# A change to a kernel

A Trainium2 kernel in raw Bass. Each change is traced through the code before it is run; then its result is given, and at the end why.

## The inputs

The reference program's inputs, by name, type and shape:

~~~text
L0_attn_x: float32 [16, 256, 128]
L0_attn_Wq: float32 [128, 128]
L0_attn_bq: float32 [128]
L0_attn_Wl: float32 [128, 32]
L0_attn_bl: float32 [32]
L0_attn_Wk: float32 [32, 128]
L0_attn_bk: float32 [128]
L0_attn_Wv: float32 [32, 128]
L0_attn_bv: float32 [128]
L0_attn_Wo: float32 [128, 128]
L0_attn_bo: float32 [128]
L0_ffn_Wqkv: float32 [6, 128, 3072]
L0_ffn_q_scale: float32 [6, 64]
L0_ffn_k_scale: float32 [6, 64]
L0_ffn_Wo: float32 [6, 1024, 128]
L0_ffn_ln_g: float32 [6, 128]
L0_ffn_ln_b: float32 [6, 128]
L0_ffn_W1: float32 [6, 128, 682]
L0_ffn_b1: float32 [6, 682]
L0_ffn_W2: float32 [6, 341, 128]
L0_ffn_b2: float32 [6, 128]
L1_attn_in_proj_w: float32 [644, 128]
L1_attn_conv_w: float32 [384, 4]
L1_attn_conv_b: float32 [384]
L1_attn_init_states: float32 [4, 64, 64]
L1_attn_dt_bias: float32 [4]
L1_attn_A_log: float32 [4]
L1_attn_D: float32 [4]
L1_attn_norm_w: float32 [256]
L1_attn_out_proj_w: float32 [128, 256]
L1_ffn_wqkv: float32 [2, 128, 1536]
L1_ffn_q_scale: float32 [2, 64]
L1_ffn_k_scale: float32 [2, 64]
L1_ffn_wo: float32 [2, 512, 128]
L1_ffn_ln_g: float32 [2, 128]
L1_ffn_ln_b: float32 [2, 128]
L1_ffn_w1: float32 [2, 128, 682]
L1_ffn_b1: float32 [2, 682]
L1_ffn_w2: float32 [2, 341, 128]
L1_ffn_b2: float32 [2, 128]
~~~

## The kernel

This version passes the check below. Parts that the changes do not touch are left out, as marked.

~~~python
from contextlib import ExitStack
import concourse.bass as bass
from concourse import mybir
ALU = mybir.AluOpType
ACT = mybir.ActivationFunctionType
F32 = mybir.dt.float32
BF16 = mybir.dt.bfloat16
I32 = mybir.dt.int32
AX_X = mybir.AxisListType.X
P = 128
NCH = 8
B, S = 2, 256
T = B * S // P
HD = 64
PAD = 64
BLK = 64
HID = 341
NF = 3
FS = [P, P, HID - 2 * P]
CHUNK = 512
# ... lines 21 to 23 left out
M_HEADS, M_INNER, M_STATE, M_TAPS = 4, 256, 64, 4
M_Z, M_X, M_B, M_C, M_DT = 0, 256, 512, 576, 640
AT_WO, AT_X1, AT_SHIFT, AT_TURN, AT_NORM, AT_BACK, AT_XN, AT_FF, AT_W2, AT_XI = 3, 4, 5, 6, 7, 8, 9, 10, 13, 14
def known(v, k):
    return isinstance(v, int) and v == k
def below(v, k):
    return isinstance(v, int) and v < k
class Stage:
    def __init__(self, sem, a, tag, heads, window, layers, pre):
        self.H, self.W, self.LAYERS = heads, window, layers
        self.NK = window + BLK
        self.NQ = heads * HD // CHUNK
        self.J = 4 * self.NQ
# ... lines 37 to 39 left out
        self.QK = 2 * self.NQ
        self.wqkv, self.wo, self.w1, self.w2 = a[pre + "wqkv"], a[pre + "wo"], a[pre + "w1"], a[pre + "w2"]
        self.vec, self.rows, self.rot, self.mask = a[tag + "_vec"], a[tag + "_rows"], a[tag + "_rot"], a[tag + "_mask"]
# ... lines 43 to 55 left out
        self.proj_full = sem(f"{tag}_proj_full")
        self.sq_ready = sem(f"{tag}_sq_ready")
        self.sum_ready = sem(f"{tag}_sum_ready")
        self.rotated = sem(f"{tag}_rotated")
# ... lines 60 to 63 left out
        self.v_stored = sem(f"{tag}_v_stored")
# ... lines 65 to 74 left out
        self.ln_turned = sem(f"{tag}_ln_turned")
        self.ln_ready = sem(f"{tag}_ln_ready")
        self.ln_back = sem(f"{tag}_ln_back")
        self.xn_stored = sem(f"{tag}_xn_stored")
        self.a_full = sem(f"{tag}_a_full")
        self.g_full = sem(f"{tag}_g_full")
        self.gelu_ready = sem(f"{tag}_gelu_ready")
        self.hid_ready = sem(f"{tag}_hid_ready")
# ... lines 83 to 153 left out
        self.dve_step = sem("s_dve_step")
# ... lines 155 to 164 left out
        self.before = self.n
# ... lines 166 to 169 left out
def build(nc, a, out):
    ctx = ExitStack()
    with ctx:
        def sb(name, shape, dt=F32):
            return ctx.enter_context(nc.sbuf_tensor(name, shape, dt))
        def sem(name):
            return ctx.enter_context(nc.semaphore(name))
        BS = B * S
# ... lines 178 to 186 left out
        hT = sb("hT", [P, B, PAD + S])
        fT = sb("fT", [P, B, 1 + S])
        xnT = sb("xnT", [P, B * S])
        xin = sb("xin", [P, T, P])
        ln_h = sb("ln_h", [P, T, P])
# ... lines 192 to 196 left out
        proj = [ctx.enter_context(nc.psum_tensor(f"proj{i}", [P, CHUNK], F32)) for i in range(2)]
        turn = [ctx.enter_context(nc.psum_tensor(f"turn{i}", [P, CHUNK], F32)) for i in range(2)]
        sc = [ctx.enter_context(nc.psum_tensor(f"sc{i}", [P, CHUNK], F32)) for i in range(2)]
        ops = ctx.enter_context(nc.psum_tensor("ops", [P, CHUNK], F32))
        acc = ctx.enter_context(nc.psum_tensor("acc", [P, CHUNK], F32))
        NP_ = 4
        prob = [sb(f"prob{i}", [P, CHUNK]) for i in range(NP_)]
        probT = [sb(f"probT{i}", [P, CHUNK]) for i in range(2)]
# ... lines 205 to 214 left out
        rcs = sb("rcs", [P, 8 * CHUNK])
# ... lines 216 to 228 left out
        wqkv = sb("wqkv", [P, 3 * 16 * HD])
        wo = sb("wo", [P, 8, P])
        w1 = sb("w1", [P, 2 * HID])
        w2 = sb("w2", [P, NF, P])
        vec = sb("vec", [P, 9])
# ... lines 234 to 236 left out
        maskf = sb("maskf", [P, 2, BLK + 64])
        mask = sb("mask", [P, 2, CHUNK], BF16)
        sq = [part((15 - i) * BS, [CHUNK]) for i in range(2)]
        rc = [rcs[:, i * CHUNK:(i + 1) * CHUNK] for i in range(4)]
        rs = [rcs[:, (4 + i) * CHUNK:(5 + i) * CHUNK] for i in range(4)]
# ... lines 242 to 247 left out
        hid = part(10 * BS, [NF, BS])
# ... lines 249 to 282 left out
        def tile_of(t):
            return t // 2, slice(PAD + P * (t % 2), PAD + P * (t % 2) + P)
# ... lines 285 to 291 left out
        def _(sp):
# ... lines 293 to 308 left out
            def layers(c, consts):
                sp.dma_start(rot[:], c.rot).then_inc(consts, 16)
                sp.dma_start(maskf[:, :, 0:c.NK], c.mask).then_inc(consts, 16)
                inner = c.H * HD
                def load_rows(L):
                    sp.dma_start(rows[:], c.rows[L].rearrange("(o n) -> o n", o=1).to_broadcast([P, 4 * HD])).then_inc(c.w_rows, 16)
                def load_qkv(L):
                    sp.dma_start(wqkv[:, 0:3 * inner], c.wqkv[L]).then_inc(c.w_qkv, 16)
                def load_o(L):
                    sp.dma_start(wo[:, 0:c.H // 2, :], c.wo[L].rearrange("(c p) n -> p c n", p=P)).then_inc(c.w_o, 16)
                def load_ff(L):
                    sp.dma_start(w1[:], c.w1[L]).then_inc(c.w_1, 16)
                    sp.dma_start(w2[:, 0:2, :], c.w2[L, 0:2 * P, :].rearrange("(c p) n -> p c n", p=P)).then_inc(c.w_2, 16)
                    sp.dma_start(w2[0:FS[2], 2, :], c.w2[L, 2 * P:HID, :]).then_inc(c.w_2, 16)
                def load_vec(L):
                    sp.dma_start(vec[:], c.vec[L]).then_inc(c.w_vec, 16)
                for load in (load_rows, load_qkv, load_o, load_ff, load_vec):
                    load(0)
                with sp.Fori(1, c.LAYERS) as L:
# ... lines 328 to 330 left out
                    sp.wait_ge(c.proj_full, n * (T * c.J))
# ... lines 332 to 347 left out
        def _(pool):
            link = Chain(pool, s.pool_step)
            pool.memset(hT[:], 0.0).then_inc(s.zeroed, 1)
            pool.memset(fT[:], 0.0).then_inc(s.zeroed, 1)
# ... lines 352 to 358 left out
            def layers(c, consts):
                per = T * 2 * c.NQ
                pool.wait_ge(consts, 32)
                with pool.Fori(0, c.LAYERS) as L:
                    pool.wait_ge(c.w_rows, L * 16 + 16)
                    tables(c)
                    with pool.Fori(0, NCH) as ch:
                        n = L * NCH + ch
                        link.enter(n, per)
                        for t in range(T):
                            for m in range(2 * c.NQ):
                                k = t * 2 * c.NQ + m
                                i = k % 4
                                pool.wait_ge(c.rotated, n * per + k + 1)
# ... lines 373 to 394 left out
        def _(act):
# ... lines 396 to 399 left out
            with act.Fori(0, NCH) as ch:
                act.wait_ge(s.e_back, ch * 2 + 1)
                copy(xnT[:], turn[1][:]).then_inc(s.e_out, 1)
                act.wait_ge(s.a_q_full, ch + 1)
                act.activation(a_q, proj[0][:], ACT.Identity, bias=a_b[:, 0:1]).then_inc(s.a_q_st, 1)
                act.wait_ge(s.a_l_full, ch + 1)
                act.activation(a_lat, proj[1][0:LATENT, :], ACT.Identity, bias=a_b[0:LATENT, 3:4]).then_inc(s.a_l_st, 1)
                act.wait_ge(s.a_k_full, ch + 1)
                act.activation(a_k, sc[0][:], ACT.Identity, bias=a_b[:, 1:2]).then_inc(s.a_k_st, 1)
# ... lines 409 to 412 left out
                def a_pT(n):
                    act.wait_ge(s.a_pt, ch * 32 + n + 1)
                    if n >= 2:
                        act.wait_ge(s.a_o_full, ch * 32 + n - 1)
                    copy(probT[n % 2][:], turn[n % 2][:]).then_inc(s.a_pT_st, 1)
                def a_oT(t):
                    act.wait_ge(s.a_ot, ch * 4 + t + 1)
                    copy(oT[:, 0, t * P:(t + 1) * P], proj[t % 2][:, 0:P]).then_inc(s.a_oT_st, 1)
                for n in range(T * AG + 1):
                    if n < T * AG:
                        a_exp(n)
                    if n >= 1:
                        a_pT(n - 1)
                    if n >= AG + 3 and (n - 3) % AG == 0:
                        a_oT((n - 3) // AG - 1)
                a_oT(T - 1)
            def layers(c, before):
                QK = c.QK
                def shift(n):
                    if not known(n, 0):
                        act.wait_ge(c.proj_full, n * (T * c.J))
                    copy(hT[64:P, :, PAD + 1:PAD + S],
# ... lines 435 to 451 stand in the diff
                    src = turn[j % 2][:].rearrange("p (r t) -> p r t", t=P)
                    dst = kT[:, 4 * bank:4 * bank + 4, b, cols] if j % 2 else qT[:, 4 * bank:4 * bank + 4, t * P:(t + 1) * P]
                    copy(dst, src).then_inc(c.qk_stored, 1)
                def exp(u, t, g):
                    act.wait_ge(c.s_less_max, u * c.G + g + 1)
                    p = prob[(t * c.G + g) % NP_][:, 0:GH * c.NK]
                    act.activation(p, p, ACT.Exp).then_inc(c.p_ready, 1)
                def pT_store(u, t, g):
                    k = t * c.G + g
                    act.wait_ge(c.p_turned, u * c.G + g + 1)
                    if not (known(u, 0) and g < 2):
                        act.wait_ge(c.o_full, u * c.G + g - 1)
                    copy(probT[k % 2][0:c.NK, :], turn[g % 2][0:c.NK, :]).then_inc(c.pT_stored, 1)
                def oT_store(u, t):
                    for i in range(c.NO):
                        act.wait_ge(c.o_turned, u * c.NO + i + 1)
                        copy(oT[:, 4 * i:4 * i + 4, t * P:(t + 1) * P],
                             turn[i % 2][:].rearrange("p (r t) -> p r t", t=P)).then_inc(c.oT_stored, 1)
                def feed_forward(m, at):
                    if at == AT_SHIFT:
                        act.wait_ge(c.x1_ready, m + 1)
                        copy(fT[64:P, :, 2:1 + S],
                             x1[64:P, :].rearrange("p (b t) -> p b t", b=B)[:, :, 0:S - 1]).then_inc(c.h_bot2, 1)
# ... lines 475 to 481 stand in the diff
                        if i >= 2:
                            act.wait_ge(c.hid_ready, m * NF + i - 1)
                        act.activation(gg[i % 2][0:FS[i], :], turn[0][0:FS[i], :], ACT.Gelu,
                                       bias=vec[0:FS[i], 6 + i:7 + i]).then_inc(c.gelu_ready, 1)
                def body(n, last=False):
                    first = known(n, 0)
                    for t in range(T):
                        u = n * T + t
# ... lines 490 to 506 stand in the diff
                            if st >= c.G and nxt:
                                for j in range(c.NQ):
                                    qk_store(u + 1, (t + 1) % T, (st - c.G) * c.NQ + j)
                            if t == T - 2 and st == c.G + 1 and not last:
                                shift(n + 1)
                            if not first:
                                feed_forward(n - 1, at)
                act.wait_ge(s.x_ready, before)
# ... lines 515 to 521 stand in the diff
                body(0)
                with act.Fori(1, c.N - 1) as n:
                    body(n)
                body(c.N - 1, last=True)
                oT_store(c.N * T - 1, T - 1)
                for at in range(AT_XI + 1):
                    feed_forward(c.N - 1, at)
            act.wait_ge(s.zeroed, 3)
            act.wait_ge(s.ones_set, 3)
            layers(lb, NCH)
            act.wait_ge(s.m_in, 96)
            act.wait_ge(s.m_zeroed, 1)
            link(act.activation(m_eA[:], m_rows[:, 1, :], ACT.Exp))
            with act.Fori(0, NCH) as ch:
                link.enter(ch, 1)
                act.wait_ge(s.e_back, 2 * NCH + 2 * ch + 1)
                copy(xnT[:], turn[1][:]).then_inc(s.e_out, 1)
                act.wait_ge(s.m_nv_st, ch + 1)
                link(act.activation(m_e[:], m_nv[:], ACT.Exp))
                act.activation(m_e[:], m_e[:], ACT.Ln, bias=1.0).then_inc(s.m_ln, 1)
                for j in range(4):
                    rows_ = P if j < 2 else M_STATE
                    act.wait_ge(s.m_proj, ch * 4 + j + 1)
                    copy(m_cin[0:rows_, j, :, XP:XP + S],
                         (proj[0], proj[1], sc[0], sc[1])[j][0:rows_, :].rearrange("p (b t) -> p b t", b=B)).then_inc(s.m_cin_st, 1)
                for i in range(2):
                    act.wait_ge(s.m_zfull, ch * 2 + i + 1)
                    act.activation(m_z[:, 2 * i:2 * i + 2, :], proj[i][:].rearrange("p (u n) -> p u n", u=2),
                                   ACT.Silu).then_inc(s.m_z_st, 1)
                for j in range(4):
                    rows_ = P if j < 2 else M_STATE
                    act.wait_ge(s.m_conv, ch * 4 + j + 1)
                    act.activation(m_xc[0:rows_, j, :], m_cv[0:rows_, j, :], ACT.Silu,
                                   bias=m_cw[0:rows_, j, M_TAPS:M_TAPS + 1]).then_inc(s.m_xc_st, 1)
                act.wait_ge(s.m_cumf, ch + 1)
                act.activation(m_ecum[:], acc[:, 64:64 + T * M_HEADS], ACT.Exp).then_inc(s.m_ecum_st, 1)
                for n in range(B * M_HEADS):
# ... lines 559 to 561 left out
                    act.activation(m_L[n % 2], turn[n % 2][:, 0:3 * P], ACT.Exp).then_inc(s.m_L_st, 1)
                for t in range(T):
                    act.wait_ge(s.m_g, ch * 4 + t + 1)
                    act.activation(m_off[:, t, :], m_y[:, t, :], ACT.Square, accum_out=m_ss[:, t:t + 1]).then_inc(s.m_ssr, 1)
                for i in range(2):
                    act.wait_ge(s.m_yt, ch * 2 + i + 1)
                    act.activation(m_yT[:, i, :], turn[i][:], ACT.Copy, scale=m_nw[:, i:i + 1]).then_inc(s.m_yT_st, 1)
                link.leave(NCH)
            layers(ld, 2 * NCH)
            with act.Fori(0, NCH) as ch:
                act.wait_ge(s.fin_t, ch + 1)
                copy(out_sb[:], turn[0][:].rearrange("p (t d) -> p t d", d=P)).then_inc(s.fin_st, 1)
                act.wait_ge(s.out_done, 16 * ch + 16)
        @block.vector
        def _(dve):
# ... lines 577 to 586 left out
            def layer_norm(src):
                for t in range(T):
                    last = dve.bn_stats(ln_st[:, t, :], src[:, t * P:(t + 1) * P])
                link(last)
                even, odd = ln_st[:, :, 1], ln_st[:, :, 4]
                dve.tensor_tensor(ln_mv[:, 0, :], even, odd, ALU.add)
                dve.tensor_tensor(ln_mv[:, 1, :], even, odd, ALU.subtract)
                link(dve.tensor_tensor(ln_mv[:, 2, :], ln_st[:, :, 2], ln_st[:, :, 5], ALU.add))
                dve.tensor_scalar(ln_mv[:, 3, :], ln_mv[:, 0, :], 0.5, None, ALU.mult)
                dve.scalar_tensor_tensor(ln_mv[:, 4, :], ln_mv[:, 1, :], 0.25, ln_mv[:, 1, :], ALU.mult, ALU.mult)
                link(dve.tensor_scalar(ln_mv[:, 5, :], ln_mv[:, 2, :], 1.0 / P, 1e-5, ALU.mult, ALU.add))
                link(dve.tensor_tensor(nw_s[:, 0:T], ln_mv[:, 4, :], ln_mv[:, 5, :], ALU.add))
                rsqrt(nw_y[:, 0:T], nw_s[:, 0:T], nw_t[:, 0:T])
                for t in range(T):
                    last = dve.tensor_scalar(ln_h[:, t, :], src[:, t * P:(t + 1) * P], ln_mv[:, 3, t:t + 1], nw_y[:, t:t + 1],
                                             ALU.subtract, ALU.mult)
                return last
# ... lines 604 to 606 left out
            def finish(ch, norm):
# ... lines 608 to 610 left out
                layer_norm(turn[0][:]).then_inc(s.e_ready, 1)
                dve.wait_ge(s.e_back, norm)
                link(dve.tensor_scalar(xi_of(ch), turn[1][:], 1.0, None, ALU.mult))
                dve.sem_inc(s.x_ready, 1)
            FINISH = LN_STEPS + 1
            with dve.Fori(0, NCH) as ch:
                link.enter(ch, LN_STEPS + 1 + T * (A_HEADS // 2) + T + 1 + FINISH)
                dve.wait_ge(s.x_in, ch * 16 + 16)
                layer_norm(xin[:].rearrange("p t d -> p (t d)")).then_inc(s.e_ready, 1)
                dve.wait_ge(s.e_turned, ch * 2 + 1)
                link(dve.tensor_copy(xT[:], turn[0][:]))
# ... lines 622 to 626 left out
                for t in range(T):
                    dve.wait_ge(s.a_v_full, ch * 4 + t + 1)
                    dve.tensor_tensor(a_v[:, t, :, 0:A_HD],
                                      acc[:, t * P:(t + 1) * P].rearrange("p (h d) -> p h d", d=A_HD),
# ... lines 631 to 657 left out
                dve.wait_ge(s.a_acc, ch + 1)
                link(dve.scalar_tensor_tensor(xT[:], acc[:], a_b[:, 2:3], xT[:], ALU.add, ALU.add))
                finish(ch, 2 * ch + 2)
                link.leave(NCH)
            def layers(c, consts):
                QK = 2 * c.NQ
                dve.wait_ge(consts, 32)
                for i in range(2):
                    link(dve.tensor_copy(mask[:, i, 0:GH * c.NK].rearrange("p (h k) -> p h k", h=GH),
                                         maskf[:, i:i + 1, 0:c.NK].to_broadcast([P, GH, c.NK])))
                per = T * (1 + RSQRT) + T * c.G * 2 + LN_STEPS + NF + 1 + 1
                def shift(n):
                    if not known(n, 0):
                        dve.wait_ge(c.proj_full, n * (T * c.J))
                    dve.tensor_scalar(hT[0:64, :, PAD:PAD + S],
                                      xi_of(n % NCH)[0:64, :].rearrange("p (b t) -> p b t", b=B),
                                      1.0, None, ALU.mult).then_inc(c.h_top, 1)
                def rotate(u, t, j):
                    k = t * QK + j
                    dve.wait_ge(c.sq_ready, u * QK + j + 1)
                    dve.tensor_reduce(ssq[:, 8 * j:8 * j + 8], sq[k % 2].rearrange("p (h d) -> p h d", d=HD),
# ... lines 679 to 685 stand in the diff
                    dve.tensor_tensor(rc[k % 4].rearrange("p (h r d) -> p h r d", r=2, d=HD // 2), q, tab[0], ALU.mult)
                    dve.tensor_tensor(rs[k % 4].rearrange("p (h r d) -> p h r d", r=2, d=HD // 2), q[:, :, ::-1, :],
                                      tab[1], ALU.mult).then_inc(c.rotated, 1)
                def inverse_norms(u, t, early):
                    w = 8 * QK
                    dve.wait_ge(c.sum_ready, (u + 1) * QK)
                    link(dve.tensor_scalar(nw_s[:, 0:w], ssq[:, 0:w], 1e-24, None, ALU.max))
                    if not early:
                        dve.wait_ge(c.roped, (u - 1) * QK)
                    rsqrt(inv[t % 2][:, 0:w], nw_s[:, 0:w], nw_t[:, 0:w])
                    dve.sem_inc(c.inv_ready, 1)
                def less_max(u, t, g):
                    k = t * c.G + g
                    v = sc[g % 2][:, 0:GH * c.NK].rearrange("p (h k) -> p h k", h=GH)
                    dve.wait_ge(c.s_full, u * c.G + g + 1)
                    if not (known(u, 0) and g < 2):
                        dve.wait_ge(c.s_less_max, u * c.G + g - 1)
                    link(dve.tensor_reduce(nmax[k % 2][:], v, AX_X, ALU.max, negate=True))
                    if not below(u * c.G + g, NP_):
                        dve.wait_ge(c.p_turned, u * c.G + g - NP_ + 1)
                    dve.tensor_tensor(prob[k % NP_][:, 0:GH * c.NK].rearrange("p (h k) -> p h k", h=GH), v,
                                      nmax[k % 2][:].rearrange("p (h o) -> p h o", o=1).to_broadcast([P, GH, c.NK]),
                                      ALU.add).then_inc(c.s_less_max, 1)
                def normalise(u, t, g, early):
                    k = t * c.G + g
                    v = ops[:, 0:GH * (HD + 1)].rearrange("p (h d) -> p h d", d=HD + 1)
                    dve.wait_ge(c.o_full, u * c.G + g + 1)
                    if not (known(u, 0) and g < 2):
                        dve.wait_ge(c.o_ready, u * c.G + g - 1)
                    link(dve.reciprocal(rden[k % 2][:, 0:GH], v[:, :, HD]))
                    if g == 0 and not early:
                        dve.wait_ge(c.o_turned, (u - 1) * c.NO)
                    dst = o_tok[t % 2][:, 0:c.H * HD].rearrange("p (w j r d) -> p w r j d", j=GH, r=2, d=HD)[:, g // 2, g % 2]
                    dve.tensor_tensor(dst, v[:, :, 0:HD],
                                      rden[k % 2][:, 0:GH].rearrange("p (h o) -> p h o", o=1).to_broadcast([P, GH, HD]),
                                      ALU.mult).then_inc(c.o_ready, 1)
                def feed_forward(m, at):
                    if at == AT_X1:
                        dve.wait_ge(c.wo_full, m + 1)
                        link(dve.tensor_tensor(x1[:], acc[:], xi_of(m % NCH), ALU.add))
                        dve.sem_inc(c.x1_ready, 1)
                        dve.tensor_scalar(fT[0:64, :, 1:1 + S], x1[0:64, :].rearrange("p (b t) -> p b t", b=B),
# ... lines 728 to 740 stand in the diff
                        dve.wait_ge(c.w2_full, m + 1)
                        link(dve.scalar_tensor_tensor(xi_of(m % NCH), acc[:], vec[:, 2:3], x1[:], ALU.add, ALU.add))
                        dve.sem_inc(c.xi_ready, 1)
                def body(n, last=False):
                    first = known(n, 0)
                    for t in range(T):
                        u = n * T + t
                        nxt = t + 1 < T or not last
                        if t == T - 1 and nxt:
                            dve.wait_ge(c.tables, (n + 1) // NCH + 1)
                        for st in range(c.G + 2):
                            at = t * (c.G + 2) + st
# ... lines 753 to 761 stand in the diff
                            if t == T - 2 and st == c.G + 1 and not last:
                                shift(n + 1)
                            if not first:
                                feed_forward(n - 1, at)
                shift(0)
                dve.wait_ge(c.tables, 1)
                for j in range(QK):
                    rotate(0, 0, j)
                inverse_norms(0, 0, True)
                body(0)
                with dve.Fori(1, c.N - 1) as n:
                    link.enter(n - 1, per)
                    body(n)
                    link.leave(c.N - 2)
                body(c.N - 1, last=True)
                for at in range(AT_XI + 1):
                    feed_forward(c.N - 1, at)
            layers(lb, s.lb_c)
            dve.wait_ge(s.m_in, 96)
            with dve.Fori(0, NCH) as ch:
                link.enter(ch, 1 + LN_STEPS + 6 + 4 * M_TAPS + 2 + B + 2 * B + 2 * B + 1 + RSQRT + 1 + FINISH)
# ... lines 783 to 785 left out
                layer_norm(turn[0][:]).then_inc(s.e_ready, 1)
# ... lines 787 to 789 left out
                link(dve.tensor_tensor(m_v[:].rearrange("p (t h) -> p t h", h=M_HEADS),
                                       acc[:, 0:T * M_HEADS].rearrange("p (t h) -> p t h", h=M_HEADS),
# ... lines 792 to 818 left out
                for b in range(B):
                    dve.wait_ge(s.m_cbf, ch * 2 + b + 1)
                    link(dve.tensor_tensor(m_cb[:, b, :], proj[b][:, 0:3 * P], upper[:], ALU.mult))
# ... lines 822 to 838 left out
                for b in range(B):
                    dve.wait_ge(s.m_yf, ch * 8 + M_HEADS * (b + 1))
                    y = m_y[:, 2 * b:2 * b + 2, :]
                    link(dve.tensor_tensor(y, (ops, acc)[b][:].rearrange("p (t n) -> p t n", t=2), y, ALU.add))
# ... lines 843 to 851 left out
                link(dve.tensor_tensor(xT[:], acc[:], xT[:], ALU.add))
# ... lines 853 to 862 left out
        def _(pe):
            def mm(o, l, r, start=True, stop=True):
                return pe.matmul(o, l, r, start=start, stop=stop, skip_group_check=True)
            def turn_tiles(dst, src):
                for t in range(T):
                    last = pe.transpose(dst[:, t * P:(t + 1) * P], src(t), ident[:])
                return last
            def finish(done):
                pe.wait_ge(s.xT_ready, done)
                turn_tiles(turn[0], lambda t: xT[:, t * P:(t + 1) * P]).then_inc(s.e_turned, 1)
                pe.wait_ge(s.e_ready, 2 * done)
                turn_tiles(turn[1], lambda t: ln_h[:, t, :]).then_inc(s.e_back, 1)
            pe.wait_ge(s.c_in, 64)
            pe.wait_ge(s.a_in, 112)
            with pe.Fori(0, NCH) as ch:
                pe.wait_ge(s.x_in, ch * 16 + 16)
                turn_tiles(turn[0], lambda t: xin[:, t, :]).then_inc(s.e_turned, 1)
                pe.wait_ge(s.e_ready, ch * 2 + 1)
                turn_tiles(turn[1], lambda t: ln_h[:, t, :]).then_inc(s.e_back, 1)
                pe.wait_ge(s.e_out, ch + 1)
                mm(proj[0][:], a_wq[:], xnT[:]).then_inc(s.a_q_full, 1)
                mm(proj[1][0:LATENT, :], a_wl[:], xnT[:]).then_inc(s.a_l_full, 1)
                pe.wait_ge(s.a_l_st, ch + 1)
                mm(sc[0][:], a_wk[:], a_lat).then_inc(s.a_k_full, 1)
                for t in range(T):
                    last = mm(acc[:, t * P:(t + 1) * P], a_lat[:, t * P:(t + 1) * P], a_wv[:])
# ... lines 889 to 891 left out
                def a_scores(n):
# ... lines 893 to 896 left out
                    for i in range(2):
                        last = mm(sc[n % 2][:, i * S:(i + 1) * S], a_qm[:, 2 * g + i, t * P:(t + 1) * P],
                                  a_k[:, (t // 2) * S:(t // 2 + 1) * S])
                    last.then_inc(s.a_s_full, 1)
                def a_turn(n):
# ... lines 902 to 904 left out
                    for i in range(4):
                        last = pe.transpose(turn[n % 2][:, i * P:(i + 1) * P], prob[n % NP_][:, i * P:(i + 1) * P], ident[:])
                    last.then_inc(s.a_pt, 1)
                def a_values(n):
# ... lines 909 to 914 left out
                    for i in range(2):
                        h = 2 * g + i
                        for u in range(2):
                            last = mm(ops[:, h * (A_HD + 1):(h + 1) * (A_HD + 1)],
# ... lines 919 to 921 left out
                def a_out_turn(t):
                    pe.wait_ge(s.a_o, ch * 4 + t + 1)
                    pe.transpose(proj[t % 2][:, 0:P], o_tok[t % 2][:, 0:P], ident[:]).then_inc(s.a_ot, 1)
                def a_out(t):
                    pe.wait_ge(s.a_oT_st, ch * 4 + t + 1)
                    return mm(acc[:, t * P:(t + 1) * P], a_wo[:], oT[:, 0, t * P:(t + 1) * P])
                for n in range(T * AG + 2):
                    if n < T * AG:
                        a_scores(n)
                    if 1 <= n <= T * AG:
                        a_turn(n - 1)
                    if n >= 2:
                        a_values(n - 2)
                    if n >= AG + 3 and (n - 3) % AG == 0:
                        a_out_turn((n - 3) // AG - 1)
                    if n >= AG + 5 and (n - 5) % AG == 0:
                        a_out((n - 5) // AG - 1)
                a_out_turn(T - 1)
                a_out(T - 1).then_inc(s.a_acc, 1)
                finish(ch + 1)
                pe.wait_ge(s.x_ready, ch + 1)
            def layers(c):
                QK = c.QK
                inner = c.H * HD
                turn_free = [None, None]
                def take_turn(i, sem_, value):
# ... lines 948 to 971 stand in the diff
                    for i in range(4):
                        last = pe.transpose(turn[j % 2][:, i * P:(i + 1) * P], rc[(t * QK + j) % 4][:, i * P:(i + 1) * P], ident[:])
                    last.then_inc(c.qk_turned, 1)
                def scores(u, t, g):
                    if not (known(u, 0) and g < 2):
                        pe.wait_ge(c.s_less_max, u * c.G + g - 1)
                    if g == 0:
                        pe.wait_ge(c.qk_stored, (u + 1) * QK)
                    mm(sc[g % 2][:, 0:GH * c.NK], identb[:], mask[:, t % 2, 0:GH * c.NK], stop=False)
                    b, cols = tile_of(t)
                    for j in range(GH):
                        h = head_of(g, j)
                        r = slice(HD * (h % 2), HD * (h % 2) + HD)
                        for blk in range(2):
                            first = cols.start + BLK * blk - c.W
                            last = mm(sc[g % 2][BLK * blk:BLK * (blk + 1), j * c.NK:(j + 1) * c.NK],
                                      qT[r, h // 2, t * P + BLK * blk:t * P + BLK * (blk + 1)],
                                      kT[r, h // 2, b, first:first + c.NK], start=False)
                    last.then_inc(c.s_full, 1)
                def turn_p(u, t, g):
                    pe.wait_ge(c.p_ready, u * c.G + g + 1)
                    take_turn(g % 2, c.pT_stored, u * c.G + g + 1)
                    for j in range(GH):
                        last = pe.transpose(turn[g % 2][0:c.NK, j * P:(j + 1) * P],
                                            prob[(t * c.G + g) % NP_][:, j * c.NK:(j + 1) * c.NK], ident[:])
                    last.then_inc(c.p_turned, 1)
                def values(u, t, g):
                    pe.wait_ge(c.pT_stored, u * c.G + g + 1)
                    if g == 0:
                        pe.wait_ge(c.v_stored, (u + 1) * QK)
                    if not (known(u, 0) and g == 0):
                        pe.wait_ge(c.o_ready, u * c.G + g)
                    for j in range(GH):
                        h = head_of(g, j)
                        for blk in range(2):
                            last = mm(ops[BLK * blk:BLK * (blk + 1), j * (HD + 1):(j + 1) * (HD + 1)],
                                      probT[(t * c.G + g) % 2][0:c.NK, j * P + BLK * blk:j * P + BLK * (blk + 1)],
                                      vb[t % 2][0:c.NK, blk, h, :])
                    last.then_inc(c.o_full, 1)
                def turn_o(u, t):
                    pe.wait_ge(c.o_ready, (u + 1) * c.G)
                    for i in range(c.NO):
                        take_turn(i % 2, c.oT_stored, u * c.NO + i + 1)
                        for r in range(4):
                            last = pe.transpose(turn[i % 2][:, r * P:(r + 1) * P],
                                                o_tok[t % 2][:, (4 * i + r) * P:(4 * i + r + 1) * P], ident[:])
                        last.then_inc(c.o_turned, 1)
                def feed_forward(m, at):
                    if at == AT_WO:
                        pe.wait_ge(c.oT_stored, (m + 1) * T * c.NO)
                        pe.wait_ge(c.w_o, (m // NCH) * 16 + 16)
                        if not known(m, 0):
                            pe.wait_ge(c.xi_ready, m)
                        for r in range(c.H // 2):
                            last = mm(acc[:], wo[:, r, :], oT[:, r, :], start=(r == 0), stop=(r == c.H // 2 - 1))
                        last.then_inc(c.wo_full, 1)
# ... lines 1028 to 1047 stand in the diff
                            pe.wait_ge(c.hid_ready, m * NF + i + 1)
                            last = mm(acc[:], w2[0:FS[i], i, :], hid[0:FS[i], i, :], start=(i == 0), stop=(i == NF - 1))
                        last.then_inc(c.w2_full, 1)
                def body(n, last=False):
                    first = known(n, 0)
                    turn_free[0], turn_free[1] = (c.qk_stored, n * (T * QK) + QK - 1), (c.qk_stored, n * (T * QK) + QK)
                    for t in range(T):
                        u = n * T + t
                        nxt = t + 1 < T or not last
                        if t == T - 1 and nxt:
                            pe.wait_ge(c.w_qkv, ((n + 1) // NCH) * 16 + 16)
                            pe.wait_ge(c.h_top, n + 2)
                            pe.wait_ge(c.h_bot, n + 2)
                        for st in range(c.G + 2):
# ... lines 1062 to 1073 stand in the diff
                                    turn_qk(u + 1, (t + 1) % T, (st - c.G) * c.NQ + j)
                            if st >= 2:
                                values(u, t, st - 2)
                            if not first:
                                feed_forward(n - 1, at)
# ... lines 1079 to 1086 stand in the diff
                with pe.Fori(1, c.N - 1) as n:
                    body(n)
                body(c.N - 1, last=True)
                turn_o(c.N * T - 1, T - 1)
                for at in range(AT_XI + 1):
                    feed_forward(c.N - 1, at)
            pe.wait_ge(s.identb_ready, 1)
            layers(lb)
            pe.wait_ge(s.m_in, 96)
            with pe.Fori(0, NCH) as ch:
                pe.wait_ge(s.m_x, ch + 1)
                turn_tiles(turn[0], lambda t: xT[:, t * P:(t + 1) * P]).then_inc(s.e_turned, 1)
                pe.wait_ge(s.e_ready, 2 * NCH + 2 * ch + 1)
                turn_tiles(turn[1], lambda t: ln_h[:, t, :]).then_inc(s.e_back, 1)
                pe.wait_ge(s.e_out, NCH + ch + 1)
                for t in range(T):
                    last = mm(acc[:, t * M_HEADS:(t + 1) * M_HEADS], xnT[:, t * P:(t + 1) * P], m_win[:, M_DT:M_DT + M_HEADS])
                last.then_inc(s.m_dtf, 1)
                for bank, lo, n in ((proj[0], M_X, P), (proj[1], M_X + P, P), (sc[0], M_B, M_STATE), (sc[1], M_C, M_STATE)):
                    mm(bank[0:n, :], m_win[:, lo:lo + n], xnT[:]).then_inc(s.m_proj, 1)
                for i in range(2):
                    pe.wait_ge(s.m_cin_st, ch * 4 + i + 1)
                    for u in range(2):
                        t = 2 * i + u
                        last = mm(proj[i][:, u * M_INNER:(u + 1) * M_INNER], xnT[:, t * P:(t + 1) * P], m_win[:, M_Z:M_Z + M_INNER])
# ... lines 1112 to 1114 left out
                for t in range(T):
                    av = [m_a[:, u * M_HEADS:(u + 1) * M_HEADS] for u in range(T)]
                    o = acc[:, 64 + t * M_HEADS:64 + (t + 1) * M_HEADS]
                    if t % 2:
                        mm(o, ONE, av[t - 1], stop=False)
                    last = mm(o, U, av[t], start=(t % 2 == 0))
                last.then_inc(s.m_cumf, 1)
                def segments(n):
# ... lines 1123 to 1127 left out
                    o = turn[n % 2]
                    mm(o[:, 0:P], am[0], U)
                    mm(o[:, P:2 * P], am[1], U)
                    mm(o[:, 2 * P:3 * P], am[0], ONE, stop=False)
                    mm(o[:, 2 * P:3 * P], m_ab[:, b * M_HEADS + h, :], U, start=False).then_inc(s.m_df, 1)
# ... lines 1133 to 1146 left out
                for b in range(B):
                    for i, (ku, qu) in enumerate(((0, 0), (1, 1), (0, 1))):
                        last = mm(proj[b][:, i * P:(i + 1) * P], m_xc[0:M_STATE, 2, (2 * b + ku) * P:(2 * b + ku + 1) * P],
                                  m_xc[0:M_STATE, 3, (2 * b + qu) * P:(2 * b + qu + 1) * P])
                    last.then_inc(s.m_cbf, 1)
                for b in range(B):
                    pe.wait_ge(s.m_xdt_st, ch * 2 + b + 1)
                    for u in range(2):
                        last = mm(sc[b][:, u * M_INNER:(u + 1) * M_INNER], m_xc[0:M_STATE, 3, (2 * b + u) * P:(2 * b + u + 1) * P],
# ... lines 1156 to 1158 left out
                for n in range(B * M_HEADS):
# ... lines 1160 to 1163 left out
                    y = (ops, acc)[b]
                    M = m_M[n % 2]
                    xh = [m_xdt[:, 2 * b + u, h * HD:(h + 1) * HD] for u in range(2)]
                    mm(y[:, h * HD:(h + 1) * HD], M[:, 0:P], xh[0])
                    mm(y[:, M_INNER + h * HD:M_INNER + (h + 1) * HD], M[:, 2 * P:3 * P], xh[0], stop=False)
                    mm(y[:, M_INNER + h * HD:M_INNER + (h + 1) * HD], M[:, P:2 * P], xh[1], start=False).then_inc(s.m_yf, 1)
                pe.wait_ge(s.m_L_st, ch * 8 + B * M_HEADS)
                pe.wait_ge(s.m_yn, ch * 4 + T)
                for j in range(2):
                    for t in range(T):
                        last = pe.transpose(turn[j][:, t * P:(t + 1) * P], m_y[:, t, j * P:(j + 1) * P], ident[:])
                    last.then_inc(s.m_yt, 1)
                for j in range(2):
                    pe.wait_ge(s.m_yT_st, ch * 2 + j + 1)
                    last = mm(acc[:], m_wout[:, j, :], m_yT[:, j, :], start=(j == 0), stop=(j == 1))
# ... lines 1179 to 1181 left out
            with pe.Fori(0, NCH) as ch:
                pe.wait_ge(s.fin_x, ch + 1)
                turn_tiles(turn[0], lambda t: xT[:, t * P:(t + 1) * P]).then_inc(s.fin_t, 1)
                pe.wait_ge(s.fin_st, ch + 1)
def _rotary(np, window, n, head):
# ... lines 1187 to 1191 left out
    scale = base[None, :] ** ((np.arange(n, dtype=f) - n // 2) / f(window // 2))[:, None]
    scale = np.concatenate([scale, scale], -1)
    sign = np.concatenate([-np.ones(head // 2, f), np.ones(head // 2, f)])[None, :]
    cos, sin = np.cos(freq), np.sin(freq) * sign
    t = np.concatenate([cos * scale * f(8.0), sin * scale * f(8.0), cos / scale, sin / scale], -1).astype(f)
    return np.ascontiguousarray(t.reshape(n // 128, 128, 4 * head).transpose(1, 0, 2))
def _masks(np, window):
# ... lines 1199 to 1201 left out
    first = band | ((j < 0) & (np.arange(128)[:, None] < 64))
    return np.ascontiguousarray(np.stack([np.where(first, -1e30, 0.0), np.where(band, -1e30, 0.0)], 1).astype(np.float32))
def kernel(**inputs):
# ... lines 1205 to 1214 left out
    cols = np.zeros((128, 4), f)
    for i, n in enumerate(("bq", "bk", "bo")):
        cols[:, i] = inputs["L0_attn_" + n]
    cols[0:32, 3] = inputs["L0_attn_bl"]
    put("a_cols", cols)
# ... lines 1220 to 1225 left out
    for tag, pre, ins, names, window, heads in (
            ("lb", "L0f_", "L0_ffn_", ("Wqkv", "Wo", "W1", "W2"), 32, 16),
            ("ld", "L1f_", "L1_ffn_", ("wqkv", "wo", "w1", "w2"), 64, 8)):
        for n, m in zip(("wqkv", "wo", "w1", "w2"), names):
# ... lines 1230 to 1251 left out
    w, bias = np.asarray(inputs["L1_attn_conv_w"]), np.asarray(inputs["L1_attn_conv_b"])
    for j, (lo, n) in enumerate(((0, 128), (128, 128), (256, 64), (320, 64))):
        cw[0:n, j, 0:4] = w[lo:lo + n]
        cw[0:n, j, 4] = bias[lo:lo + n]
# ... lines 1256 to 1265 left out
~~~

## The check

Each version is built for the chip and then run in the instruction-level simulator with its race detector on. The run must end, and the outputs must be finite and agree with the reference within bounds. A version can fail by a data race, a semaphore race, a deadlock, NaN or inf, wrong values, a read of memory that it has not written, or a refusal by the build. The simulator fills memory that was never written with NaN and refuses most reads of bytes that still belong to an earlier tile.

## Change 1, to the kernel above

~~~diff
--- before.py
+++ after.py
@@ -435,17 +435,17 @@
                          xi_of(n % NCH)[64:P, :].rearrange("p (b t) -> p b t", b=B)[:, :, 0:S - 1]).then_inc(c.h_bot, 1)
                 def squares(u, t, j):
                     k = t * QK + j
-                    act.wait_ge(c.proj_full, u * c.J + j + 1)
+                    act.wait_ge(c.proj_full, u * c.J + 2 * j + 1)
                     if not (known(u, 0) and j < 2):
                         act.wait_ge(c.sum_ready, u * QK + j - 1)
-                    act.activation(sq[k % 2], proj[j % 2][:], ACT.Square).then_inc(c.sq_ready, 1)
+                    act.activation(sq[k % 2], proj[0][:], ACT.Square).then_inc(c.sq_ready, 1)
                 def v_store(u, t, j, early):
-                    act.wait_ge(c.proj_full, u * c.J + QK + j + 1)
+                    act.wait_ge(c.proj_full, u * c.J + 2 * j + 2)
                     if not early:
                         act.wait_ge(c.o_full, (u - 1) * c.G)
                     blk, bank = j // c.NQ, j % c.NQ
                     copy(vb[t % 2][0:c.NK, blk, 8 * bank:8 * bank + 8, 0:HD],
-                         proj[j % 2][0:c.NK, :].rearrange("p (h d) -> p h d", d=HD)).then_inc(c.v_stored, 1)
+                         proj[1][0:c.NK, :].rearrange("p (h d) -> p h d", d=HD)).then_inc(c.v_stored, 1)
                 def qk_store(u, t, j):
                     act.wait_ge(c.qk_turned, u * QK + j + 1)
                     bank, b, cols = j // 2, t // 2, tile_of(t)[1]
@@ -475,7 +475,7 @@
                     if at == AT_XN:
                         act.wait_ge(c.w_vec, (m // NCH) * 16 + 16)
                         act.wait_ge(c.ln_back, m + 1)
-                        act.activation(xnT[:], turn[1][:], ACT.Identity, bias=vec[:, 1:2], scale=vec[:, 0:1]).then_inc(c.xn_stored, 1)
+                        act.activation(xnT[:], acc[:], ACT.Identity, bias=vec[:, 1:2], scale=vec[:, 0:1]).then_inc(c.xn_stored, 1)
                     if AT_FF <= at < AT_FF + NF:
                         i = at - AT_FF
                         act.wait_ge(c.g_full, m * NF + i + 1)
@@ -490,17 +490,14 @@
                         nxt = t + 1 < T or not last
                         for st in range(c.G + 2):
                             at = t * (c.G + 2) + st
-                            if nxt:
-                                for j in range(2 * st, min(2 * st + 2, c.J)):
-                                    if j < QK:
-                                        squares(u + 1, (t + 1) % T, j)
-                                    else:
-                                        v_store(u + 1, (t + 1) % T, j - QK, first and t == 0)
+                            if nxt and st < QK:
+                                squares(u + 1, (t + 1) % T, st)
+                                v_store(u + 1, (t + 1) % T, st, first and t == 0)
                             if st < c.G:
                                 exp(u, t, st)
                             if 1 <= st <= c.G:
                                 pT_store(u, t, st - 1)
-                            if st == 1 and not (first and t == 0):
+                            if st == 2 and not (first and t == 0):
                                 if t == 1 and not first:
                                     act.wait_ge(c.wo_full, n)
                                 oT_store(u - 1, (t - 1) % T)
@@ -515,7 +512,6 @@
                 shift(0)
                 for j in range(QK):
                     squares(0, 0, j)
-                for j in range(QK):
                     v_store(0, 0, j, True)
                 for j in range(QK):
                     qk_store(0, 0, j)
@@ -679,7 +675,7 @@
                                       AX_X, ALU.add).then_inc(c.sum_ready, 1)
                     if not known(u, 0) and (QK == 4 or not known(u, 1)):
                         dve.wait_ge(c.qk_turned, u * QK + j - 3)
-                    q = proj[j % 2][:].rearrange("p (h r d) -> p h r d", r=2, d=HD // 2)
+                    q = proj[0][:].rearrange("p (h r d) -> p h r d", r=2, d=HD // 2)
                     kind = 2 * HD * (j % 2)
                     tab = [rots[:, t % 2:t % 2 + 1, kind + i * HD:kind + (i + 1) * HD].rearrange("p o (r d) -> p o r d", r=2)
                            .to_broadcast([P, 8, 2, HD // 2]) for i in range(2)]
@@ -728,13 +724,13 @@
                                           1.0, None, ALU.mult).then_inc(c.h_top2, 1)
                     if at == AT_NORM:
                         dve.wait_ge(c.ln_turned, m + 1)
-                        layer_norm(turn[0][:]).then_inc(c.ln_ready, 1)
+                        layer_norm(acc[:]).then_inc(c.ln_ready, 1)
                     if AT_FF <= at < AT_FF + NF:
                         i = at - AT_FF
                         dve.wait_ge(c.w_vec, (m // NCH) * 16 + 16)
                         dve.wait_ge(c.a_full, m * NF + i + 1)
                         dve.wait_ge(c.gelu_ready, m * NF + i + 1)
-                        link(dve.scalar_tensor_tensor(hid[0:FS[i], i, :], turn[1][0:FS[i], :], vec[0:FS[i], 3 + i:4 + i],
+                        link(dve.scalar_tensor_tensor(hid[0:FS[i], i, :], acc[0:FS[i], :], vec[0:FS[i], 3 + i:4 + i],
                                                       gg[i % 2][0:FS[i], :], ALU.add, ALU.mult))
                         dve.sem_inc(c.hid_ready, 1)
                     if at == AT_XI:
@@ -753,9 +749,9 @@
                             if st < c.G:
                                 less_max(u, t, st)
                             if nxt:
-                                for j in range(2 * st, min(2 * st + 2, QK)):
-                                    rotate(u + 1, (t + 1) % T, j)
-                                if st == c.NQ - 1:
+                                if st < QK:
+                                    rotate(u + 1, (t + 1) % T, st)
+                                if st == QK - 1:
                                     inverse_norms(u + 1, (t + 1) % T, first and t == 0)
                             if st >= 2:
                                 normalise(u, t, st - 2, first and t < 2)
@@ -948,24 +944,20 @@
                     if turn_free[i] is not None:
                         pe.wait_ge(*turn_free[i])
                     turn_free[i] = (sem_, value)
-                def project(u, t, j):
-                    if j >= 2:
-                        i = j - 2
-                        if i < QK:
-                            pe.wait_ge(c.rotated, u * QK + i + 1)
-                        else:
-                            pe.wait_ge(c.v_stored, u * QK + i - QK + 1)
-                    elif not known(u, 0):
-                        pe.wait_ge(c.v_stored, u * QK + j - 1)
+                def project_qk(u, t, j):
+                    if not (known(u, 0) and j == 0):
+                        pe.wait_ge(c.rotated, u * QK + j)
                     b, cols = tile_of(t)
-                    if j < QK:
-                        o = (j % 2) * inner + (j // 2) * CHUNK
-                        mm(proj[j % 2][:], hT[:, b, cols], wqkv[:, o:o + CHUNK]).then_inc(c.proj_full, 1)
-                    else:
-                        blk, bank = (j - QK) // c.NQ, (j - QK) % c.NQ
-                        first = cols.start + BLK * blk - c.W
-                        o = 2 * inner + bank * CHUNK
-                        mm(proj[j % 2][0:c.NK, :], hT[:, b, first:first + c.NK], wqkv[:, o:o + CHUNK]).then_inc(c.proj_full, 1)
+                    o = (j % 2) * inner + (j // 2) * CHUNK
+                    mm(proj[0][:], hT[:, b, cols], wqkv[:, o:o + CHUNK]).then_inc(c.proj_full, 1)
+                def project_v(u, t, j):
+                    if not (known(u, 0) and j == 0):
+                        pe.wait_ge(c.v_stored, u * QK + j)
+                    b, cols = tile_of(t)
+                    blk, bank = j // c.NQ, j % c.NQ
+                    first = cols.start + BLK * blk - c.W
+                    o = 2 * inner + bank * CHUNK
+                    mm(proj[1][0:c.NK, :], hT[:, b, first:first + c.NK], wqkv[:, o:o + CHUNK]).then_inc(c.proj_full, 1)
                 def turn_qk(u, t, j):
                     pe.wait_ge(c.roped, u * QK + j + 1)
                     take_turn(j % 2, c.qk_stored, u * QK + j + 1)
@@ -1028,20 +1020,19 @@
                     if at == AT_TURN:
                         pe.wait_ge(c.h_top2, m + 1)
                         pe.wait_ge(c.h_bot2, m + 1)
-                        take_turn(0, c.ln_ready, m + 1)
-                        turn_tiles(turn[0], lambda t: fT[:, t // 2, 1 + P * (t % 2):1 + P * (t % 2) + P]).then_inc(c.ln_turned, 1)
+                        turn_tiles(acc, lambda t: fT[:, t // 2, 1 + P * (t % 2):1 + P * (t % 2) + P]).then_inc(c.ln_turned, 1)
                     if at == AT_BACK:
                         pe.wait_ge(c.ln_ready, m + 1)
-                        take_turn(1, c.xn_stored, m + 1)
-                        turn_tiles(turn[1], lambda t: ln_h[:, t, :]).then_inc(c.ln_back, 1)
+                        turn_tiles(acc, lambda t: ln_h[:, t, :]).then_inc(c.ln_back, 1)
                     if AT_FF <= at < AT_FF + NF:
                         i = at - AT_FF
                         pe.wait_ge(c.w_1, (m // NCH) * 16 + 16)
                         pe.wait_ge(c.xn_stored, m + 1)
                         take_turn(0, c.gelu_ready, m * NF + i + 1)
                         mm(turn[0][0:FS[i], :], w1[:, HID + i * P:HID + i * P + FS[i]], xnT[:]).then_inc(c.g_full, 1)
-                        take_turn(1, c.hid_ready, m * NF + i + 1)
-                        mm(turn[1][0:FS[i], :], w1[:, i * P:i * P + FS[i]], xnT[:]).then_inc(c.a_full, 1)
+                        if i > 0:
+                            pe.wait_ge(c.hid_ready, m * NF + i)
+                        mm(acc[0:FS[i], :], w1[:, i * P:i * P + FS[i]], xnT[:]).then_inc(c.a_full, 1)
                     if at == AT_W2:
                         pe.wait_ge(c.w_2, (m // NCH) * 32 + 32)
                         for i in range(NF):
@@ -1062,12 +1053,12 @@
                             at = t * (c.G + 2) + st
                             if st < c.G:
                                 scores(u, t, st)
-                            if nxt:
-                                for j in range(2 * st, min(2 * st + 2, c.J)):
-                                    project(u + 1, (t + 1) % T, j)
+                            if nxt and st < QK:
+                                project_qk(u + 1, (t + 1) % T, st)
+                                project_v(u + 1, (t + 1) % T, st)
                             if 1 <= st <= c.G:
                                 turn_p(u, t, st - 1)
-                            if st == 1 and not (first and t == 0):
+                            if st == 2 and not (first and t == 0):
                                 turn_o(u - 1, (t - 1) % T)
                             if st >= c.G and nxt:
                                 for j in range(c.NQ):
@@ -1079,8 +1070,9 @@
                 pe.wait_ge(c.w_qkv, 16)
                 pe.wait_ge(c.h_top, 1)
                 pe.wait_ge(c.h_bot, 1)
-                for j in range(c.J):
-                    project(0, 0, j)
+                for j in range(QK):
+                    project_qk(0, 0, j)
+                    project_v(0, 0, j)
                 for j in range(QK):
                     turn_qk(0, 0, j)
                 body(0)
~~~

### Trace

1. Hunks in diff order.
- ACT `squares`/`v_store`: q/k squares always read `proj[0]`, v copies always read `proj[1]`; `proj_full` thresholds become `2*j+1` and `2*j+2`.
- ACT `AT_XN`: reads `acc` in place of `turn[1]`.
- ACT `body`: one square and one v copy per `st < QK`; `oT_store` moves from st 1 to st 2. In the prologue both calls share one loop.
- DVE `rotate`: reads `proj[0]`. `AT_NORM` normalises from `acc`; the `AT_FF` product reads `acc`.
- DVE `body`: one rotate per `st < QK`, `inverse_norms` at `st == QK - 1`.
- PE `project` splits into `project_qk` (bank `proj[0]`) and `project_v` (bank `proj[1]`).
- PE `feed_forward`: `AT_TURN`, `AT_BACK` and the `a_full` matmul write `acc`; three `take_turn` calls go, and a `hid_ready` wait for `i > 0` comes.
- PE `body` and prologue: interleaved projections, `turn_o` at st 2.

2. Counting `proj_full`. For stage lb, NQ = 16*64/512 = 2, QK = 4, J = 8; for ld, NQ = 1, QK = 2, J = 4. PE issues qk0, v0, qk1, v1, so tile u adds 2*QK = J. Square j waits u*J+2j+1, which is its own matmul; v copy j waits u*J+2j+2, also its own. `shift(n+1)` waits (n+1)*T*J, and all of tile T-1 is projected by st = QK-1 of t = T-2. The counts agree.

3. Is `proj[0]` overwritten too early? `project_qk` j waits `rotated >= u*QK + j`, which is reached only after rotate j-1's second product, the last reader of that bank. ACT's square came before it through `sq_ready`. For `proj[1]`, `v_stored >= u*QK + j` means v copy j-1 finished. At j = 0 of u = 1 the values are 4 and 4, all of tile 0. Both banks are guarded.

4. Does the prologue stall? PE: qk0, v0, then qk1 waits `rotated` 1. ACT: square 0, v copy 0, square 1; DVE's rotate 0 needs only `sq_ready` 1. At j = 2 the square waits `sum_ready` 1, given by rotate 0. `inverse_norms` follows all four rotates and precedes `body(0)`, as `turn_qk` needs. No cycle arises.

5. Steady loop, lb (G = 4 if `c.G` is heads/4; its definition is left out, though `head_of` grouping and the stage length fit). At st 1 PE waits `rotated >= (u+1)*4+1`, from DVE st 0, fed by ACT st 0. `v_store` waits `o_full >= u*G`, which the previous tile's last `values` supplies. Rotate's `qk_turned` threshold at j = 3 is (u+1)*4, all turned in the previous tile. `turn_o` at st 2 waits `o_ready >= u*G`, from the previous tile's `normalise`; ACT copies at its own st 2 after `pT_store`, matching PE's order. `AT_WO` is at = 3, after st 2 of t = 0, so `oT_stored` can reach (m+1)*T*NO. At t = 1 the copy waits `wo_full >= n`, which is m+1. These orders hold for ld also, where `turn_o` at st 2 precedes `turn_qk` on PE and `oT_store` precedes `qk_store` on ACT.

6. Now `acc`, which carries the entire feed-forward chain. `AT_WO` writes it; DVE reads it in `link(dve.tensor_tensor(x1[:], acc[:], ...))`, and `h_top2` is raised later on DVE. `AT_TURN` waits `h_top2 >= m+1`, so the x1 read is over. `AT_NORM` ends with `ln_ready`, attached to the last of four reads; `AT_BACK` waits it. ACT reads in `AT_XN` and raises `xn_stored`; FF i = 0 waits `xn_stored >= m+1` before `mm(acc[0:FS[i], :], ...)`. Up to that point each reuse is closed.

7. FF i = 1 waits `hid_ready >= m*3+1`, so DVE has read product 0. FF i = 2 waits m*3+2, so product 1 is read. What protects product 2's input, `acc[0:85]`, from the next writer? The next writer is `AT_W2`, i = 0:
`pe.wait_ge(c.hid_ready, m * NF + i + 1)` then `mm(acc[:], w2[0:FS[i], i, :], ..., start=(i == 0), ...)`.
At i = 0, m = 0 the threshold is 1, already met before FF i = 1 was even issued. The reader is DVE's `scalar_tensor_tensor(hid[0:FS[i], i, :], acc[0:FS[i], :], ...)` with i = 2, which raises `hid_ready` to 3 only afterwards. PE asks for 3 only at W2's i = 2, two matmuls too late. The `w_2` wait concerns a weight load.

8. Might some PE wait between at = 12 and at = 13 cover it indirectly? In lb, at 12 is t = 2, st 0 and at 13 is st 1. At st 1 PE runs `scores(u,t,1)`, waiting `s_less_max >= u*G`, an earlier value; `project_qk` 1, waiting rotate 0, which DVE issues at st 0 before its `feed_forward`; `project_v` 1, waiting on ACT; `turn_p(u,t,0)`, waiting `p_ready` from exp 0, whose `less_max` 0 is also before DVE's at 12, and `take_turn(0)`, waiting `gelu_ready >= m*3+3`. That last increment is the very one which releases DVE's read, via `dve.wait_ge(c.gelu_ready, m * NF + i + 1)`. `values` does not run at st 1. None of these implies DVE's read has completed.

9. In the epilogue, `for at in range(AT_XI + 1): feed_forward(c.N - 1, at)` puts W2 straight behind FF i = 2, with even less between them: PE can write after its own matmul, while DVE still waits for the Gelu. The Trainium skill's PSUM page says a TensorE write and a VectorE read on the same bank and quadrant must be kept apart by semaphores, and that the hardware does not arbitrate. Here the same bytes are involved, rows 0 to 84, all 512 columns. The product went through `turn[1]` before, so W2's early start did not touch it.

10. Remaining places. The dropped `take_turn` entries leave `turn[1]` to `turn_p`, `turn_o` and `turn_qk`, each still followed by its own storing semaphore. Operands are legal: one PSUM input per DVE product, fp32 in `acc`, one bank. `inverse_norms` at st 3 (lb) or 1 (ld) precedes `turn_qk` at st G.

11. Weighing: no cycle was found, so execution reaches `body(1)` of lb. There W2's first matmul would overwrite `acc` with nothing ordering it after DVE's third gated product. Wrong values would follow on schedules where PE wins, but the missing order exists on every schedule, and the race detector should meet it first. The forecast is a data race on `acc`.

Verdict before the run: it fails with a data race (chance of passing: 4 in 100).

### Result

The version failed with a data race.

~~~text
PsumBankConflict: PSUM bank conflict (core 0): PE WRITE(acc) and the earlier DVE READ(acc) both use PSUM bank 7, partitions 0-31, and nothing orders them: the earlier instruction is DVE instruction #1489 and engine PE is only synchronized with DVE instructions through #1488.
Prior Instruction I-3742 : DVE TensorScalarPtr wait:S[lb_gelu_ready]>=R[DVE_tmp_3738] out=[dt.float32@region_set+6144:[[8192, 85], [1, 512]]] in=[dt.float32@acc_set:[[512, 85], [1, 512]], dt.float32@vec_set+5:[[9, 85], [1, 1]], dt.float32@region_set+4096:[[8192, 85], [1, 512]]] op0=AluOpType.add reverse0=False op1=AluOpType.mult reverse1=False apply_transpose=False is_tensor_scalar_addr=False is_scalar_tensor_tensor=True is_tensor_tensor_scan=False negate_second_output=False  update:S[s_dve_step]++1
Current Instruction I-7999 :  PE Matmult wait:S[lb_hid_ready]>=R[PE_tmp_7909] out=[dt.float32@acc_set:[[512, 128], [1, 512]]] in=[dt.float32@region_set+5120:[[8192, 128], [1, 512]], dt.float32@w2_set:[[384, 128], [1, 128]]] start_tensor_calc=True stop_tensor_calc=False tile_size=(128, 128) tile_position=(0, 0) 
~~~

## Trying a fix

Step 7 found this. I-3742, DVE instruction #1489, writes `region_set+6144`, `hid` slice 2, from `acc` rows 0 to 84; I-7999 is the `AT_W2` matmul on slice 0, `region_set+5120`. PE must wait for all NF products before that first write.

~~~diff
--- before.py
+++ after.py
@@ -1037,5 +1037,5 @@
                         pe.wait_ge(c.w_2, (m // NCH) * 32 + 32)
                         for i in range(NF):
-                            pe.wait_ge(c.hid_ready, m * NF + i + 1)
+                            pe.wait_ge(c.hid_ready, m * NF + NF)
                             last = mm(acc[:], w2[0:FS[i], i, :], hid[0:FS[i], i, :], start=(i == 0), stop=(i == NF - 1))
                         last.then_inc(c.w2_full, 1)
~~~

With `hid_ready` at `m * NF + NF`, all three DVE reads of `acc` precede the first W2 write. No cycle arises: DVE's last product needs only `a_full`, `gelu_ready` and `w_vec`, all supplied by work placed before `AT_W2`. The other uses of `acc` are closed by `h_top2`, `ln_ready`, `xn_stored` and `xi_ready`. The risk left is a fault in the moved projections or `turn_o` that the first one hid, likely small. Chance of passing: 90 in 100.

The patched version passed the check.

The run confirms the cure: with the stronger wait the check found no further fault, in the moved projections and `turn_o` included (not run on a chip). It adds no needless order before the first W2 matmul; the repeats at i = 1 and 2 ask nothing new. W2 can no longer start while the third product is pending, which sharing `acc` demands. Keeping that product in `turn[1]` would also mend it, but would give up that part of the change.

## Why change 1 failed

The rule is from the Trainium skill's PSUM page: a TensorE write and a VectorE read in one bank and quadrant must be semaphore-guarded, since hardware does not arbitrate. Before the change W2 wrote `acc` too, but the product stood in `turn[1]`, which `take_turn(1, c.hid_ready, ...)` guarded. A chip could go wrong here too: a collision error and wrong reads, or a product overwritten before it is read (not run).

The trace in hindsight. The forecast was right. Step 7 decided it, and step 8 rules out an indirect order.

Step 6 is false in "the last of four reads": `layer_norm` reads `acc` eight times, four `bn_stats` and four `tensor_scalar`; `ln_ready` sits on the eighth. Its "entire feed-forward chain" is too wide as well, since the gate product stays in `turn[0]`. Step 7 is false in "before FF i = 1 was even issued": only its `acc` matmul has that wait; its `turn[0]` matmul, issued first, has no `hid_ready` wait.

Step 5's G = 4 rests on left-out lines, and the order through `link` does too. The failing run settles the race between W2 and product 2, likely in the loop, since the message's waits use registers. The epilogue case of step 9 was likely not the one reported; the patched version closes both, as they share the line.

To carry over. When a PSUM tile moves into a bank that a later matmul group starts on, check that the group's first matmul is ordered, by its own wait or through others, after the last reader of the old contents; a wait per input chunk may come too late.
